# Banded self-attention, masked cross-attention and gated experts over 16 batches

A Trainium2 kernel in raw Bass, and a series of changes to it. Each change is traced through the code, then its result is given.

The kernel runs three phases on one core: self-attention over all 16 batches, cross-attention with one period per batch, and a loop over 18 experts. In cross-attention the sync engine loads context rows, masks and residuals, and the gpsimd engine builds biases and splits operands into a high and a low part. The tensor engine computes scores, transposes the probabilities, and forms the values and the projection in PSUM banks. The scalar engine takes exponentials and copies high parts, while the vector engine reduces scores and subtracts to get low parts. Counting semaphores order the engines, with most waits in cross-attention written as a count per batch plus an offset, and many buffers alternate between an even and an odd batch.

## The inputs

The reference program's inputs, by name, type and shape:

~~~text
x: float32 [16, 100, 128]
ctx_1024: float32 [16, 1444, 128]
mask_BxSxS2_bk1: bool [16, 100, 1444]
L0_attn_WQ: float32 [128, 128]
L0_attn_WK: float32 [128, 128]
L0_attn_WV: float32 [128, 128]
L0_xattn_W_Q: float32 [1024, 128]
L0_xattn_b_Q: float32 [1024]
L0_xattn_W_K: float32 [1024, 128]
L0_xattn_b_K: float32 [1024]
L0_xattn_W_V: float32 [1024, 128]
L0_xattn_b_V: float32 [1024]
L0_xattn_W_out: float32 [128, 1024]
L0_xattn_b_out: float32 [128]
L0_ffn_Wg: float32 [128, 16]
L0_ffn_W1: float32 [16, 128, 256]
L0_ffn_b1: float32 [16, 256]
L0_ffn_W11: float32 [16, 128, 256]
L0_ffn_b11: float32 [16, 256]
L0_ffn_W2: float32 [16, 256, 128]
L0_ffn_b2: float32 [16, 128]
L0_ffn_Ws1: float32 [128, 512]
L0_ffn_bs1: float32 [512]
L0_ffn_Ws11: float32 [128, 512]
L0_ffn_bs11: float32 [512]
L0_ffn_Ws2: float32 [512, 128]
L0_ffn_bs2: float32 [128]
~~~

## The kernel

This version passes the check below. Parts that the changes do not touch are left out, as marked.

~~~python
from contextlib import ExitStack
import concourse.bass as bass
from concourse import mybir
F32 = mybir.dt.float32
F32R = mybir.dt.float32r
U8 = mybir.dt.uint8
ALU = mybir.AluOpType
ACT = mybir.ActivationFunctionType
AX = mybir.AxisListType
NB, S, D = 16, 100, 128
SK = 1444
H, DK = 16, 64
NE, HID = 16, 256
NX = NE + 2
NTOK = NB * S
EPS = 1e-5
BAND = 64
LOWER, UPPER = BAND // 2, (BAND - 1) // 2
MASKED = -1e30
PAD = -3e38
CB = 4
NC = NB // CB
KT = 12
LASTK = SK - 11 * 128
SHIFT = 128 - LASTK - 4
CW = 362
SKP = 4 * CW
FT = 12
NT = FT + 1
QR = 128 // H
HALF = 64
NG = 6
WIDTH = [256] * 5 + [320]
KPB = [2] * 5 + [1]
STEPS = [(g, k) for g in range(NG) for k in range(0, KT, KPB[g])]
NSTEP = len(STEPS)
PSLOTS = 6
TSLOTS = 4
MSLOTS = 3
QROUNDS = H // 2
PREP = 3 + QROUNDS
def tiles_of(g):
    return [2 * g, 2 * g + 1] + ([FT] if g == NG - 1 else [])
def rows_of(t):
    return 128 if t < FT else HALF
def group_of(t):
    return min(t // 2, NG - 1)
def steps_to(g):
    return sum(gg <= g for gg, _ in STEPS)
# ... lines 50 to 64 left out
ORDER = period()
LENGTH = len(ORDER)
LAG = 3
def lagged(j, db):
    return (j - LAG, db) if j >= LAG else (j - LAG + NSTEP, db - 1)
# ... lines 70 to 89 left out
ROUNDS, GROUPS = shared_banks()
# ... lines 91 to 136 left out
def wait_apart(engine, sem, b, per, plus, passed):
    if not isinstance(b, int) or b * per + plus > 0:
        engine.wait_ge(sem, at(b, per, plus))
        if not isinstance(b, int):
            engine.sem_inc(passed, 1)
def at(b, per, plus):
    return b * per + plus
def decoder(nc, x, ctx_in, mask, wq_s, wk_s, wv_s, W_Q, b_Q, W_K, b_K, W_V, b_V, W_out, b_out,
            Wg, W1, b1, W11, b11, W2, b2, Ws1, bs1, Ws11, bs11, Ws2, bs2, out):
    with ExitStack() as whole:
        def psum_banks(n, name):
            return whole.enter_context(nc.psum_tensor(name, [128, n, 512], F32))
        def keep(name, shape, dt=F32):
            return whole.enter_context(nc.sbuf_tensor(name, shape, dt))
# ... lines 151 to 153 left out
        VO = keep("VO", [128, H, 2, D], F32R)
# ... lines 155 to 157 left out
        nat_in = whole.enter_context(nc.semaphore("nat_in"))
        x1_dram = nc.dram_tensor("x1_dram", (NB, S, D), F32, kind="Internal").ap()
        n2hi_dram = nc.dram_tensor("n2hi_dram", (NB, D, S), F32, kind="Internal").ap()
        n2lo_dram = nc.dram_tensor("n2lo_dram", (NB, D, S), F32, kind="Internal").ap()
        x2_dram = nc.dram_tensor("x2_dram", (NTOK, D), F32, kind="Internal").ap()
        self_attention(nc, x, wq_s, wk_s, wv_s, W_Q, b_Q, W_K, b_K, W_V, b_V, W_out, b_out,
                       banks, ident, A_hi, A_lo, VO, u, c_all,
                       x1_dram, n2hi_dram, n2lo_dram, ctx_in, nat, nat_in)
        cross_attention(nc, ctx_in, mask, banks, ident, A_hi, A_lo, VO, u, c_all,
                        x1_dram, n2hi_dram, n2lo_dram, x2_dram, nat, nat_in)
        experts(nc, Wg, W1, b1, W11, b11, W2, b2, Ws1, bs1, Ws11, bs11, Ws2, bs2,
                banks, ident, x2_dram, out)
class Chain:
    def __init__(self, engine, sem):
        self.engine, self.sem, self.count = engine, sem, 0
    def __call__(self, ins):
        ins.then_inc(self.sem, 1)
        self.count += 1
        self.engine.wait_ge(self.sem, self.count)
def load_ctx(sp, nat, ctx_b, nat_in):
    sp.dma_start(nat[:, 0:KT - 1, :], ctx_b[0:(KT - 1) * 128, :].rearrange("(t p) d -> p t d", p=128))\
        .then_inc(nat_in, 16)
    sp.dma_start(nat[SHIFT:SHIFT + LASTK, KT - 1, :], ctx_b[(KT - 1) * 128:SK, :]).then_inc(nat_in, 16)
def self_attention(nc, x, wq_s, wk_s, wv_s, W_Q, b_Q, W_K, b_K, W_V, b_V, W_out, b_out,
                   banks, ident, A_hi, A_lo, VO, u, c_all,
                   x1_dram, n2hi_dram, n2lo_dram, ctx_in, nat, nat_in):
    with ExitStack() as ctx:
        def sb(name, shape, dt=F32):
            return ctx.enter_context(nc.sbuf_tensor(name, shape, dt))
        def sem(name):
            return ctx.enter_context(nc.semaphore(name))
        xt = sb("xt", [S, NB, D])
# ... lines 190 to 240 left out
        R_SMALL, R_WOT, R_A, R_VO, R_CONST, R_C = 0, 1, 5, 9, 13, 14
        with nc.Block() as block:
            @block.sync
            def _(sp):
                for c in range(NC):
                    sp.dma_start(chunk(xt, c), x[c * CB:(c + 1) * CB].rearrange("b q d -> q b d"))\
                        .then_inc(x_in[c], 16)
                for t, w in ((wsq, wq_s), (wsk, wk_s), (wsv, wv_s)):
                    sp.dma_start(t[:, :], w).then_inc(self_in, 16)
                sp.wait_ge(nat_zeroed, 1)
                load_ctx(sp, nat, ctx_in[0], nat_in)
                for c in range(NC):
                    sp.wait_ge(x1_ready, c + 1)
                    sp.dma_start(x1_dram[c * CB:(c + 1) * CB].rearrange("b q d -> q b d"), chunk(xt, c))\
                        .then_inc(stored, 16)
                    sp.wait_ge(nT_lo, c + 1)
                    for t, w in ((n2hi, n2hi_dram), (n2lo, n2lo_dram)):
                        sp.dma_start(w[c * CB:(c + 1) * CB].rearrange("b d q -> d b q"),
                                     t[:, cols(c)].bitcast(F32).rearrange("p (b q) -> p b q", b=CB))\
                            .then_inc(stored, 16)
                sp.wait_ge(stored, 16 * 3 * NC)
            @block.gpsimd
            def _(pool):
                link = Chain(pool, pool_chain)
                link(pool.memset(ident[:, :], 0.0))
                pool.affine_select(out=ident[:, :], in_=ident[:, :], compare_op=ALU.not_equal, fill=1.0,
                                   base=0, pattern=[[-1, 128]], channel_multiplier=1).then_inc(consts, 1)
                link(pool.memset(band[:, :], float(D) ** -0.5))
                link(pool.affine_select(out=band[:, :], in_=band[:, :], compare_op=ALU.is_ge, fill=0.0,
                                        base=LOWER, pattern=[[1, S]], channel_multiplier=-1))
                pool.affine_select(out=band[:, :], in_=band[:, :], compare_op=ALU.is_ge, fill=0.0,
                                   base=UPPER, pattern=[[-1, S]], channel_multiplier=1).then_inc(consts, 1)
                pool.memset(ones[:, :], 1.0).then_inc(consts, 1)
                pool.memset(wpad[:, :], 0.0).then_inc(consts, 1)
                pool.memset(nat[:, KT - 1, :], 0.0).then_inc(nat_zeroed, 1)
                pool.wait_ge(wqk_in, 16 * 4)
                link(pool.tensor_tensor(bb[:, :], bQ[:, :], bK[:, :], ALU.mult))
                pool.tensor_copy(bbrep[:, :, :], bb[:, :].unsqueeze(1).to_broadcast([DK, QR, H]))\
                    .then_inc(bias_made, 1)
                pool.wait_ge(wv_in, 16 * 4)
                pool.tensor_copy(bVrep[:, :, :], bV[:, :].unsqueeze(2).to_broadcast([DK, H, S]))\
                    .then_inc(bias_made, 1)
            @block.scalar
            def _(act):
                for t, w in ((wQ, W_Q), (wK, W_K)):
                    act.dma_start(t[:, :, :], w.rearrange("(h j) d -> j h d", j=DK)).then_inc(wqk_in, 16)
                for t, w in ((bQ, b_Q), (bK, b_K)):
                    act.dma_start(t[:, :], w.rearrange("(h j) -> j h", j=DK), allow_slow_non_contiguous=True).then_inc(wqk_in, 16)
                act.dma_start(wo[:, :], W_out).then_inc(wv_in, 16)
                act.dma_start(wV[:, :, :], W_V.rearrange("(h j) d -> j h d", j=DK)).then_inc(wv_in, 16)
                act.dma_start(bV[:, :], b_V.rearrange("(h j) -> j h", j=DK), allow_slow_non_contiguous=True).then_inc(wv_in, 16)
                act.dma_start(bo[:, :], b_out.rearrange("(a d) -> a d", a=1)).then_inc(wv_in, 16)
                def std(n):
                    act.wait_ge(var_ready, n + 1)
                    act.activation(st[:, 3, (n % NC) * CB:(n % NC + 1) * CB],
                                   st[:, 2, (n % NC) * CB:(n % NC + 1) * CB], ACT.Sqrt).then_inc(std_ready, 1)
                for c in range(NC):
                    std(c)
                for c in range(NC):
                    act.wait_ge(xT_ready, c + 1)
                    act.copy(xnT[:, cols(c)], bank(c, width=CB * S)).then_inc(xT_copied, 1)
                def split_hi(n, r, dst, scale=1.0):
                    act.wait_ge(w_ready, r + 1)
                    act.activation(dst[:, 4 * n:4 * n + 4, :], bank(wbank(r), a=4), ACT.Copy, scale=scale)\
                        .then_inc(w_hi, 1)
                for n in range(4):
                    split_hi(n, R_A + n, A_hi[:, :, :], 0.125)
                for n in range(4):
                    split_hi(n, R_VO + n, VO[:, :, 0, :])
                for c in range(NC):
                    act.wait_ge(q_ready, c + 1)
                    act.copy(qT[:, cols(c)], bank(c, width=CB * S)).then_inc(q_copied, 1)
                for c in range(NC):
                    act.wait_ge(v_ready, c + 1)
                    act.copy(chunk(v, c), bank(c, S, a=CB)).then_inc(v_copied, 1)
                for c in range(NC):
                    act.wait_ge(s_shifted, c + 1)
                    act.activation(chunk(pr, c), chunk(pr, c), ACT.Exp).then_inc(s_exp, 1)
                for c in range(NC):
                    act.wait_ge(pT_ready, c + 1)
                    act.copy(chunk(prT, c), bank(c, S, CB * S, a=CB)).then_inc(pT_copied, 1)
                for c in range(NC):
                    std(NC + c)
                for c in range(NC):
                    act.wait_ge(nT_ready, c + 1)
                    act.copy(n2hi[:, cols(c)], bank(c, width=CB * S)).then_inc(nT_hi, 1)
            @block.vector
            def _(dve):
# ... lines 329 to 366 left out
                for n in range(4):
                    dve.wait_ge(w_hi, 4 + n + 1)
                    dve.tensor_tensor(VO[:, 4 * n:4 * n + 4, 1, :], bank(wbank(R_VO + n), a=4),
                                      VO[:, 4 * n:4 * n + 4, 0, :].bitcast(F32), ALU.subtract).then_inc(w_done, 1)
                dve.wait_ge(w_ready, R_CONST + 1)
                dve.tensor_copy(const_row[:, :], bank(wbank(R_CONST), S, D)).then_inc(w_done, 1)
# ... lines 373 to 517 left out
def cross_attention(nc, ctx_in, mask, banks, ident, A_hi, A_lo, VO, u, c_all,
                    x1_dram, n2hi_dram, n2lo_dram, x2_dram, nat, nat_in):
    with ExitStack() as ctx:
        def sb(name, shape, dt=F32):
            return ctx.enter_context(nc.sbuf_tensor(name, shape, dt))
        def sem(name):
            return ctx.enter_context(nc.semaphore(name))
        def pair(name, shape, dt=F32):
            return [sb(f"{name}{i}", shape, dt) for i in range(2)]
        ctx_hi, ctx_lo = pair("ctx_hi", [128, KT, D], F32R), pair("ctx_lo", [128, KT, D], F32R)
        ctxT_hi, ctxT_lo = pair("ctxT_hi", [128, SKP], F32R), pair("ctxT_lo", [128, SKP], F32R)
        qh, ql = pair("qh", [128, NT * 128], F32R), pair("ql", [128, NT * 128], F32R)
        qf = pair("qf", [128, 2, S])
        n2 = pair("n2", [128, 2, S], F32R)
        x1, x2 = pair("x1", [S, D]), pair("x2", [S, D])
        masks = [sb(f"mask{i}", [128, SK], U8) for i in range(MSLOTS)]
        mask_half = sb("mask_half", [HALF, SK], U8)
        bias = pair("bias", [128, SKP])
        probs = [sb(f"probs{i}", [128, SKP]) for i in range(PSLOTS)]
        probs_half = sb("probs_half", [HALF, SKP])
        pT_hi = [sb(f"pT_hi{i}", [128, 512], F32R) for i in range(TSLOTS)]
        pT_lo = [sb(f"pT_lo{i}", [128, 512], F32R) for i in range(TSLOTS)]
        oT_hi, oT_lo = sb("oT_hi", [128, S * H], F32R), sb("oT_lo", [128, S * H], F32R)
        c_cur = pair("c_cur", [128, NT])
        nmax = sb("nmax", [128, 2, PSLOTS + 1])
        rsum = sb("row_sum", [128, PSLOTS + 1])
        rinv = sb("row_inv", [128, PSLOTS + 1])
        zeroed = sem("zeroed")
        passed_sp, passed_pool, passed_dve = sem("passed_sp"), sem("passed_pool"), sem("passed_dve")
        rows_in = [sem("rows_in0"), sem("rows_in1")]
        x1_in = [sem("x1_in0"), sem("x1_in1")]
        mask_in = [sem(f"mask_in{i}") for i in range(MSLOTS)]
        mask_half_in = sem("mask_half_in")
        c_here = sem("c_here")
        ctx_split = sem("ctx_split")
        ctx_hi_made = sem("ctx_hi_made")
        bias_ready = sem("bias_ready")
# ... lines 555 to 557 left out
        values_done = sem("values_done")
        out_hi, out_lo = sem("out_hi"), sem("out_lo")
        prep_ready, prep_hi, prep_read = sem("prep_ready"), sem("prep_hi"), sem("prep_read")
        q_split = sem("q_split")
        qf_begun = sem("qf_begun")
        x2_begun = sem("x2_begun")
        proj_ready, x2_ready, x2_stored = sem("proj_ready"), sem("x2_ready"), sem("x2_stored")
        S_BANK, T_BANK, O_BANK = 0, 4, 6
        def out_bank(g):
            return O_BANK + g % 2
        def misc_bank(kind, r):
            return O_BANK + 1 - ROUNDS[kind, r][0] % 2
        def tslot(b_odd, j):
            return (NSTEP * b_odd + j) % TSLOTS
        def slot(t):
            return t % PSLOTS if t < FT else PSLOTS
        def prob(t):
            return probs[t % PSLOTS] if t < FT else probs_half
        def known(b):
            return isinstance(b, int)
        def here(b, db):
            return not known(b) or 0 <= b + db < NB
        def wait(engine, sem, b, per, plus):
            if not known(b) or b * per + plus > 0:
                engine.wait_ge(sem, at(b, per, plus))
        def periods(engine, emit):
            emit(-1, 1)
            emit(0, 0)
            with engine.Fori(1, NB - 2, 2) as b:
                emit(b, 1)
                emit(b + 1, 0)
            emit(NB - 1, 1)
            emit(NB, 0)
        with nc.Block() as block:
            @block.sync
            def _(sp):
                sp.wait_ge(zeroed, 2 * 3)
                def load_rows(b, odd):
                    for part, w in enumerate((n2hi_dram, n2lo_dram)):
                        wait_apart(sp, prep_ready, b, PREP, -PREP, passed_sp)
                        w_b = w[b] if known(b) else w[bass.ds(b, 1)].rearrange("a k d -> (a k) d")
                        sp.dma_start(n2[odd][:, part, :].bitcast(F32), w_b).then_inc(rows_in[odd], 16)
                    if known(b) and b == 0:
                        return
                    wait_apart(sp, ctx_split, b, 3, 0, passed_sp)
                    wait_apart(sp, prep_ready, b, PREP, 3 - PREP, passed_sp)
                    load_ctx(sp, nat, ctx_in[b] if known(b) else ctx_in[bass.ds(b, 1)].rearrange("a k d -> (a k) d"),
                             nat_in)
                def load_x1(b, odd):
                    x_b = x1_dram[b] if known(b) else x1_dram[bass.ds(b, 1)].rearrange("a k d -> (a k) d")
                    sp.dma_start(x1[odd][:, :], x_b).then_inc(x1_in[odd], 16)
                def load_mask(b, t):
                    q0, nq = t * QR, rows_of(t) // H
                    if known(b):
                        src = mask[b, q0:q0 + nq, :]
                    else:
                        src = mask[bass.ds(b, 1), q0:q0 + nq, :].rearrange("a q k -> (a q) k")
                    dst = masks[t % MSLOTS] if t < FT else mask_half
                    if t < FT:
                        before = t - MSLOTS + 1 if t >= MSLOTS else t - MSLOTS - 1 + 1
                        wait_apart(sp, bias_ready, b, NT, before, passed_sp)
                    else:
                        wait_apart(sp, bias_ready, b, NT, 0, passed_sp)
                    sp.dma_start(dst[:, :], src.unsqueeze(1).to_broadcast([nq, H, SK]))\
                        .then_inc(mask_in[t % MSLOTS] if t < FT else mask_half_in, 16)
                def emit(b, odd):
                    if here(b, 1):
                        load_rows(b + 1, 1 - odd)
                    if known(b) and b < 0:
                        load_x1(0, 0)
                    for t in range(NT):
                        if here(b, 0):
                            load_mask(b, t)
                        if t == 9 and here(b, -1):
                            wait_apart(sp, x2_ready, b, 1, 0, passed_sp)
                            dst = x2_dram[bass.ds((b - 1) * S, S), :] if not known(b) else \
                                x2_dram[(b - 1) * S:b * S, :]
                            sp.dma_start(dst, x2[1 - odd][:, :]).then_inc(x2_stored, 16)
                    if here(b, 0) and here(b, 1):
                        wait_apart(sp, x2_stored, b, 16, 0, passed_sp)
                        load_x1(b + 1, 1 - odd)
                periods(sp, emit)
                sp.wait_ge(x2_stored, 16 * NB)
            @block.gpsimd
            def _(pool):
                for i in range(2):
                    pool.memset(bias[i][:, SK:SKP], PAD).then_inc(zeroed, 1)
                    for t in (qh, ql):
                        pool.memset(t[i][:, S * H:NT * 128].bitcast(F32), 0.0).then_inc(zeroed, 1)
                order = pool_order()
                def emit(b, odd):
                    def make_bias(db, t):
                        i = odd if db == 0 else 1 - odd
                        n = rows_of(t)
                        if t == 0:
                            b_abs = b + db
                            wait(pool, bias_ready, b_abs, NT, -NT)
                            src = c_all[:, b_abs, :] if known(b_abs) else \
                                c_all[:, bass.ds(b_abs, 1), :].rearrange("p a t -> p (a t)")
                            pool.tensor_copy(c_cur[i][:, :], src).then_inc(c_here, 1)
                            wait(pool, c_here, b_abs, 1, 1)
                        if t < FT:
# ... lines 660 to 666 left out
                    for _, kind, db, j in order:
# ... lines 668 to 676 left out
                        elif kind == "split":
                            i = 1 - odd
                            part = slice(4 * j, 4 * j + 4)
                            if j == 0:
                                wait(pool, values_done, b + db, NSTEP, -NSTEP)
                                wait_apart(pool, nat_in, b + db, 32, 32, passed_pool)
                            pool.tensor_scalar(ctx_hi[i][:, part, :], nat[:, part, :], 1.0, 1.0, ALU.mult, ALU.mult)\
                                .then_inc(ctx_hi_made, 1)
                            wait(pool, ctx_hi_made, b + db, 3, j + 1)
                            pool.tensor_tensor(ctx_lo[i][:, part, :], nat[:, part, :],
                                               ctx_hi[i][:, part, :].bitcast(F32), ALU.subtract)\
                                .then_inc(ctx_split, 1)
                        elif kind == "prep":
                            i, n = 1 - odd, j - 3
                            wait(pool, prep_hi, b + db, PREP, j + 1)
                            dst = ql[i][:, 0:S * H].rearrange("p (q h) -> p h q", h=H)[:, 2 * n:2 * n + 2, :]
                            hi = qh[i][:, 0:S * H].rearrange("p (q h) -> p h q", h=H)[:, 2 * n:2 * n + 2, :]
                            pool.tensor_tensor(dst, qf[n % 2][:, :, :], hi.bitcast(F32), ALU.subtract)\
                                .then_inc(q_split, 1)
                def start():
                    pool.wait_ge(zeroed, 2 * 3)
                start()
                periods(pool, emit)
            @block.scalar
            def _(act):
                order = act_order()
                def emit(b, odd):
                    for _, kind, db, j in order:
                        if not here(b, db):
                            continue
                        i = odd if db == 0 else 1 - odd
                        if kind == "exp":
                            n, s = rows_of(j), slot(j)
                            wait(act, scores_taken, b + db, 2 * NT, 2 * j + 2)
                            act.activation(prob(j)[0:n, :], prob(j)[0:n, :], ACT.Exp,
                                           bias=nmax[0:n, 1, s:s + 1], scale=-1.0,
                                           accum_out=rsum[0:n, s:s + 1]).then_inc(exp_done, 1)
                        elif kind == "step":
                            g, _ = STEPS[j]
                            w = WIDTH[g] * KPB[g]
                            wait(act, turned, b + db, NSTEP, j + 1)
                            wait(act, values_done, b + db, NSTEP, j + 1 - TSLOTS)
                            act.copy(pT_hi[tslot(i, j)][:, 0:w], banks[:, T_BANK + j % 2, 0:w]).then_inc(turned_hi, 1)
                        elif kind == "out":
                            wait(act, values_done, b + db, NSTEP, steps_to(j))
                            wait(act, proj_ready, b + db, 1, 0)
                            cs = slice(256 * j, 256 * j + WIDTH[j])
                            act.copy(oT_hi[:, cs], banks[:, out_bank(j), 0:WIDTH[j]]).then_inc(out_hi, 1)
                        elif kind == "prep":
                            if j < 3:
                                wait(act, prep_ready, b + db, PREP, j + 1)
                                w = min(512, SKP - 512 * j)
                                src = banks[:, misc_bank(kind, j), 0:512]
                                if j == 2:
                                    act.copy(ctxT_hi[i][:, 1024:1408], src[:, 0:384])
                                    act.copy(ctxT_hi[i][:, 1408:SKP], src[:, 384 + SHIFT:512]).then_inc(prep_hi, 1)
                                else:
                                    act.copy(ctxT_hi[i][:, 512 * j:512 * j + w], src[:, 0:w]).then_inc(prep_hi, 1)
                            else:
                                wait(act, prep_read, b + db, PREP, j + 1)
                                n = j - 3
                                dst = qh[i][:, 0:S * H].rearrange("p (q h) -> p h q", h=H)[:, 2 * n:2 * n + 2, :]
                                act.copy(dst, qf[n % 2][:, :, :]).then_inc(prep_hi, 1)
                periods(act, emit)
            @block.vector
            def _(dve):
                order = dve_order()
                def emit(b, odd):
                    for _, kind, db, j in order:
# ... lines 746 to 748 left out
                        if kind == "score":
                            t, half = j // 2, j % 2
                            n, s = rows_of(t), slot(t)
                            if half == 0:
                                wait(dve, bias_ready, b + db, NT, t + 1)
# ... lines 754 to 765 left out
                            dve.tensor_tensor_reduce(
                                prob(t)[0:n, cs].rearrange("p (a k) -> p a k", a=2), src,
                                bias[(t + i) % 2][0:n, cs].rearrange("p (a k) -> p a k", a=2), -1.0, first,
                                ALU.add, ALU.min, nmax[0:n, half, s:s + 1]).then_inc(scores_taken, 1)
                        elif kind == "recip":
                            n, s = rows_of(j), slot(j)
                            wait(dve, exp_done, b + db, NT, j + 1)
                            dve.reciprocal(rinv[0:n, s:s + 1], rsum[0:n, s:s + 1]).then_inc(recip_done, 1)
                        elif kind == "step":
                            g, _ = STEPS[j]
                            w = WIDTH[g] * KPB[g]
                            wait(dve, turned_hi, b + db, NSTEP, j + 1)
                            dve.tensor_tensor(pT_lo[tslot(i, j)][:, 0:w], banks[:, T_BANK + j % 2, 0:w],
                                              pT_hi[tslot(i, j)][:, 0:w].bitcast(F32), ALU.subtract)\
                                .then_inc(turned_lo, 1)
                        elif kind == "out":
                            wait(dve, out_hi, b + db, NG, j + 1)
                            cs = slice(256 * j, 256 * j + WIDTH[j])
                            dve.tensor_tensor(oT_lo[:, cs], banks[:, out_bank(j), 0:WIDTH[j]], oT_hi[:, cs].bitcast(F32),
                                              ALU.subtract).then_inc(out_lo, 1)
                        elif kind == "prep":
                            src = banks[:, misc_bank(kind, j), 0:512]
                            if j < 3:
                                wait(dve, prep_hi, b + db, PREP, j + 1)
                                w = min(512, SKP - 512 * j)
                                if j == 2:
                                    dve.tensor_tensor(ctxT_lo[i][:, 1024:1408], src[:, 0:384],
                                                      ctxT_hi[i][:, 1024:1408].bitcast(F32), ALU.subtract)
                                    dve.tensor_tensor(ctxT_lo[i][:, 1408:SKP], src[:, 384 + SHIFT:512],
                                                      ctxT_hi[i][:, 1408:SKP].bitcast(F32), ALU.subtract)\
                                        .then_inc(prep_read, 1)
                                else:
                                    dve.tensor_tensor(ctxT_lo[i][:, 512 * j:512 * j + w], src[:, 0:w],
                                                      ctxT_hi[i][:, 512 * j:512 * j + w].bitcast(F32), ALU.subtract)\
                                        .then_inc(prep_read, 1)
                            else:
                                wait(dve, prep_ready, b + db, PREP, j + 1)
                                n = j - 3
                                wait(dve, q_split, b + db, QROUNDS, n - 1)
                                parts = src[:, 0:4 * S].rearrange("p (h a q) -> p a h q", h=2, a=2)
                                dve.tensor_tensor(qf[n % 2][:, :, :], parts[:, 0, :, :],
                                                  u[:, 2 * n:2 * n + 2].unsqueeze(2).to_broadcast([128, 2, S]),
# ... lines 808 to 811 left out
                        elif kind == "project":
                            wait(dve, proj_ready, b + db, 1, 1)
                            wait(dve, x1_in[i], b + db, 8, 8 if i else 16)
                            out_main, out_rest = (banks[0:S, misc_bank(kind, 0), n * D:(n + 1) * D] for n in range(2))
                            dve.tensor_tensor(x2[i][:, :], out_main, x1[i][:, :], ALU.add).then_inc(x2_begun, 1)
                            wait(dve, x2_begun, b + db, 1, 1)
                            dve.tensor_tensor(x2[i][:, :], out_rest, x2[i][:, :], ALU.add).then_inc(x2_ready, 1)
                periods(dve, emit)
            @block.tensor
            def _(pe):
                pe.wait_ge(zeroed, 2 * 3)
                def score(b, i, n):
                    t, half = n // 2, n % 2
                    rows = slice(t * 128, (t + 1) * 128)
                    if n == 0:
                        wait(pe, q_split, b, QROUNDS, QROUNDS)
                        wait(pe, prep_read, b, PREP, PREP)
                    wait(pe, scores_taken, b, 2 * NT, n - 1)
                    for qpart, kparts in ((qh[i], (ctxT_hi[i], ctxT_lo[i])), (ql[i], (ctxT_hi[i],))):
                        for kpart in kparts:
                            first = qpart is qh[i] and kpart is ctxT_hi[i]
                            for c in (2 * half, 2 * half + 1):
                                last = pe.matmul(banks[:, S_BANK + c, 0:CW], qpart[:, rows],
                                                 kpart[:, c * CW:(c + 1) * CW], start=first, stop=qpart is ql[i])
                    last.then_inc(scores_ready, 1)
                def turn(b, j):
                    g, k0 = STEPS[j]
                    if k0 == 0:
                        wait(pe, probs_ready, b, NT, tiles_of(g)[-1] + 1)
                    wait(pe, turned_lo, b, NSTEP, j - 1)
                    for kk in range(KPB[g]):
                        k = k0 + kk
                        c0 = k * 128 if k < KT - 1 else SKP - 128
                        for n, t in enumerate(tiles_of(g)):
                            r = rows_of(t)
                            at_col = kk * WIDTH[g] + n * 128
                            last = pe.transpose(banks[:, T_BANK + j % 2, at_col:at_col + r],
                                                prob(t)[0:r, c0:c0 + 128], ident[0:r, 0:r])
                    last.then_inc(turned, 1)
                def values(b, i, j):
                    g, k0 = STEPS[j]
                    w = WIDTH[g]
                    wait(pe, turned_lo, b, NSTEP, j + 1)
                    if k0 == 0:
                        wait(pe, out_lo, b, NG, g - 1)
                        kind, db, r = GROUPS[g]
                        if kind == "project":
# ... lines 859 to 873 left out
                def prep(b, i, r):
# ... lines 875 to 879 left out
                    if r < 3:
                        if r == 0:
                            wait(pe, nat_in, b, 32, 32)
                        for n in range(4):
                            last = pe.transpose(banks[:, bank, n * 128:(n + 1) * 128], nat[:, 4 * r + n, :], ident[:, :])
                    else:
                        if r == 3:
                            wait(pe, rows_in[i], b, 16, 16 if i else 32)
                        for k in range(2):
                            h = 2 * (r - 3) + k
                            dst = banks[:, bank, 2 * k * S:2 * (k + 1) * S]
                            pe.matmul(dst, A_hi[:, h, :], n2[i][:, :, :].rearrange("p a q -> p (a q)"),
                                      start=True, stop=False)
                            last = pe.matmul(dst[:, 0:S], A_lo[:, h, :], n2[i][:, 0, :], start=False, stop=True)
                    last.then_inc(prep_ready, 1)
                def project(b):
                    wait(pe, out_lo, b, NG, NG)
                    if known(b):
                        pe.wait_ge(prep_read, min(PREP * (b + 2), PREP * NB))
                    else:
                        wait(pe, prep_read, b, PREP, 2 * PREP)
                    both, main = (banks[0:S, misc_bank("project", 0), 0:w] for w in (2 * D, D))
                    for h in range(H):
                        last_head = h == H - 1
                        if not last_head:
                            pe.matmul(both, oT_hi[:, h:S * H:H], VO[:, h, :, :].rearrange("p a d -> p (a d)"),
                                      start=(h == 0), stop=False)
                        pe.matmul(main, oT_lo[:, h:S * H:H], VO[:, h, 0, :], start=False, stop=False)
                        if last_head:
                            pe.matmul(both, oT_hi[:, h:S * H:H], VO[:, h, :, :].rearrange("p a d -> p (a d)"),
                                      start=False, stop=True).then_inc(proj_ready, 1)
                def emit(b, odd):
                    for _, kind, db, j in ORDER:
                        if kind == "step":
                            jj, dd = lagged(j, db)
                            if here(b, dd):
                                values(b + dd, odd if dd % 2 == 0 else 1 - odd, jj)
                            if here(b, db):
                                turn(b + db, j)
# ... lines 919 to 927 left out
TT = (NTOK + 127) // 128
TPAD = TT * 128
TG = [slice(4 * g, min(4 * g + 4, TT)) for g in range((TT + 3) // 4)]
NTG = len(TG)
LASTROWS = NTOK - (TT - 1) * 128
CT = 400
UNITS = [(m, c) for c in range(NTOK // CT) for m in range(HID // 128)]
NU = len(UNITS)
def experts(nc, Wg, W1, b1, W11, b11, W2, b2, Ws1, bs1, Ws11, bs11, Ws2, bs2,
            banks, ident, x2_dram, out):
    with ExitStack() as ctx:
        def sb(name, shape, dt=F32):
            return ctx.enter_context(nc.sbuf_tensor(name, shape, dt))
        def sem(name):
            return ctx.enter_context(nc.semaphore(name))
        def pair(name, shape, dt=F32):
            return [sb(f"{name}{i}", shape, dt) for i in range(2)]
# ... lines 945 to 965 left out
        gates_dram = nc.dram_tensor("gates_dram", (NX, NTOK), F32, kind="Internal").ap()
# ... lines 967 to 989 left out
        def wait(engine, sem, e, per, plus):
            if not known(e) or e * per + plus > 0:
                engine.wait_ge(sem, at(e, per, plus))
# ... lines 993 to 1010 left out
        with nc.Block() as block:
            @block.sync
            def _(sp):
                for g in range(NTG - 1):
                    sp.dma_start(y[:, TG[g], :], x2_dram[tcols(g), :].rearrange("(t p) d -> p t d", p=128))\
                        .then_inc(e_x_in[g], 16)
                sp.dma_start(y[0:LASTROWS, TT - 1, :], x2_dram[(TT - 1) * 128:NTOK, :])\
                    .then_inc(e_x_in[NTG - 1], 16)
                def load(e, odd, a, b, c):
                    wait(sp, down_split, e, 1, -1)
                    for n, w in enumerate((a, b)):
                        sp.dma_start(w_raw[odd][:, n, :], w).then_inc(w_in[odd], 16)
                    sp.dma_start(w_raw[odd][:, 2, :].rearrange("p (m d) -> p m d", m=2),
                                 c.rearrange("(m p) d -> p m d", p=128)).then_inc(w_in[odd], 16)
                def load_gates(e, odd, row):
                    wait(sp, gated_done, e, NU, -NU)
                    sp.dma_start(gate_rows[odd][:, :], row.to_broadcast([128, NTOK])).then_inc(gates_in[odd], 16)
                load(0, 0, W1[0], W11[0], W2[0])
                load(1, 1, W1[1], W11[1], W2[1])
                sp.wait_ge(gates_stored, 16)
                for e in range(2):
                    load_gates(e, e, gates_dram[e:e + 1, :])
                with sp.Fori(2, NE - 1, 2) as e:
                    for odd in range(2):
                        one = bass.ds(e + odd, 1)
                        load(e + odd, odd, *(w[one].rearrange("a k d -> (a k) d") for w in (W1, W11, W2)))
                        load_gates(e + odd, odd, gates_dram[one, :])
                for n in range(2):
                    cs = slice(n * HID, (n + 1) * HID)
                    load(NE + n, n, Ws1[:, cs], Ws11[:, cs], Ws2[cs, :])
                    load_gates(NE + n, n, gates_dram[NE + n:NE + n + 1, :])
                for g in range(NTG):
                    sp.wait_ge(y_added, g + 1)
                    if g < NTG - 1:
                        sp.dma_start(out[tcols(g), :].rearrange("(t p) d -> p t d", p=128), y[:, TG[g], :])\
                            .then_inc(e_stored, 16)
                    else:
                        sp.dma_start(out[(TT - 1) * 128:NTOK, :], y[0:LASTROWS, TT - 1, :]).then_inc(e_stored, 16)
                sp.wait_ge(e_stored, 16 * NTG)
            @block.gpsimd
            def _(pool):
                for n in range(NE):
                    pool.memset(order16[:, n:n + 1], float(NE - n)).then_inc(e_consts, 1)
                pool.memset(gates[:, :, NE:NX], 1.0).then_inc(e_consts, 1)
                def emit(e, odd):
                    if known(e) and e == NX:
                        return
                    wait(pool, gates_in[odd], e, 8, 8 + (8 if odd == 0 else 0))
                    for n, (m, c) in enumerate(UNITS):
                        wait(pool, hid_done, e, NU, n + 1)
                        wait(pool, hlo_done, e, NU, n - 3)
                        pool.tensor_tensor(gated[:, n % 4, :], hid[n % 2][:, :],
                                           gate_rows[odd][:, c * CT:(c + 1) * CT], ALU.mult).then_inc(gated_done, 1)
                turns(pool, emit)
            @block.scalar
            def _(act):
# ... lines 1067 to 1077 left out
                def split_up(e, odd):
                    wait(act, w_in[odd], e, 24, 24 + (24 if odd == 0 else 0))
                    wait(act, ab_ready, e, NU, -NU)
                    act.copy(w_hi[odd][:, 0:2, :], w_raw[odd][:, 0:2, :]).then_inc(up_hi, 1)
                def split_down(e, odd):
                    wait(act, out_done, e, NTG, -NTG)
                    act.copy(w_hi[odd][:, 2, :], w_raw[odd][:, 2, :]).then_inc(down_hi, 1)
                std(0)
                for g in range(NTG):
                    if g + 1 < NTG:
                        std(g + 1)
                    act.wait_ge(tT_ready, g + 1)
                    act.copy(t_hi[:, tcols(g)], bank(g, width=128 * ntiles(g))).then_inc(tT_hi, 1)
                split_up(0, 0)
                act.wait_ge(b_ready, 1)
                act.copy(b_cols[:, :, :], bank(7, width=4 * NX, a=2)).then_inc(b_copied, 1)
                act.wait_ge(g_diff, 1)
                act.activation(top[:, 3, :], top[:, 2, :], ACT.Exp).then_inc(g_exp, 1)
                for g in range(NTG):
                    act.wait_ge(gT_ready, g + 1)
                    act.copy(gatesT[:, tcols(g)], bank(g, NX, 128 * ntiles(g))).then_inc(gT_copied, 1)
                act.wait_ge(gT_copied, NTG)
                act.dma_start(gates_dram[:, :], gatesT[:, 0:NTOK]).then_inc(gates_stored, 16)
                def emit(e, odd):
                    for n in range(NU):
                        if behind(e, odd, n):
# ... lines 1104 to 1106 left out
                            if bn == 0:
                                wait(act, out_done, be, NTG, -NTG)
                            act.copy(h_hi[bodd][:, m, c * CT:(c + 1) * CT], gated[:, bn % 4, :]).then_inc(hhi_done, 1)
                        if known(e) and e == NX:
                            continue
# ... lines 1112 to 1123 left out
                for g in range(0, NTG, 2):
                    act.wait_ge(out_done, (NX - 1) * NTG + g + 1)
                    act.copy(yT[:, g * CT:(g + 1) * CT], bank(4 + g, width=CT)).then_inc(out_copied, 1)
            @block.vector
            def _(dve):
# ... lines 1129 to 1302 left out
_INS = ["x", "ctx_1024", "mask_BxSxS2_bk1", "L0_attn_WQ", "L0_attn_WK", "L0_attn_WV",
# ... lines 1304 to 1307 left out
def kernel(**inputs):
# ... lines 1309 to 1314 left out
    for name in _INS:
        a = _np.ascontiguousarray(inputs[name])
        arrays[f"in_{name}"] = a
        args.append(nc.dram_tensor(f"in_{name}", a.shape, _mybir.dt.from_np(a.dtype), kind="ExternalInput").ap())
    res = nc.dram_tensor("out_0", (NTOK, D), F32, kind="ExternalOutput").ap()
# ... lines 1320 to 1323 left out
~~~

## The check

Each version is built for the chip and then run in the instruction-level simulator with its race detector on. The run must end, and the outputs must be finite and agree with the reference within bounds. A version can fail by a data race (a PSUM bank conflict among them), a semaphore race, a deadlock, NaN or inf, wrong values, a read of memory that it has not written, or a refusal by the build. The simulator fills memory that was never written with NaN and refuses most reads of bytes that still belong to an earlier tile.

## Change 1, to the kernel above

This one passes the check and is taken as given; a later change starts from it.

~~~diff
--- before.py
+++ after.py
@@ -565,6 +565,9 @@
         S_BANK, T_BANK, O_BANK = 0, 4, 6
         def out_bank(g):
             return O_BANK + g % 2
+        def by_head(t, g):
+            q0 = 256 * g // H
+            return t[:, :].rearrange("p (h q) -> p h q", h=H)[:, :, q0:q0 + WIDTH[g] // H]
         def misc_bank(kind, r):
             return O_BANK + 1 - ROUNDS[kind, r][0] % 2
         def tslot(b_odd, j):
~~~

## Change 2, on top of change 1

~~~diff
--- before.py
+++ after.py
@@ -534,7 +534,7 @@
         mask_half = sb("mask_half", [HALF, SK], U8)
         bias = pair("bias", [128, SKP])
         probs = [sb(f"probs{i}", [128, SKP]) for i in range(PSLOTS)]
-        probs_half = sb("probs_half", [HALF, SKP])
+        probs_half = sb("probs_half", [128, SKP])
         pT_hi = [sb(f"pT_hi{i}", [128, 512], F32R) for i in range(TSLOTS)]
         pT_lo = [sb(f"pT_lo{i}", [128, 512], F32R) for i in range(TSLOTS)]
         oT_hi, oT_lo = sb("oT_hi", [128, S * H], F32R), sb("oT_lo", [128, S * H], F32R)
@@ -594,7 +594,7 @@
         with nc.Block() as block:
             @block.sync
             def _(sp):
-                sp.wait_ge(zeroed, 2 * 3)
+                sp.wait_ge(zeroed, 2 * 3 + 1)
                 def load_rows(b, odd):
                     for part, w in enumerate((n2hi_dram, n2lo_dram)):
                         wait_apart(sp, prep_ready, b, PREP, -PREP, passed_sp)
@@ -643,6 +643,7 @@
                 sp.wait_ge(x2_stored, 16 * NB)
             @block.gpsimd
             def _(pool):
+                pool.memset(probs_half[:, :], 0.0).then_inc(zeroed, 1)
                 for i in range(2):
                     pool.memset(bias[i][:, SK:SKP], PAD).then_inc(zeroed, 1)
                     for t in (qh, ql):
@@ -697,7 +698,7 @@
                             pool.tensor_tensor(dst, qf[n % 2][:, :, :], hi.bitcast(F32), ALU.subtract)\
                                 .then_inc(q_split, 1)
                 def start():
-                    pool.wait_ge(zeroed, 2 * 3)
+                    pool.wait_ge(zeroed, 2 * 3 + 1)
                 start()
                 periods(pool, emit)
             @block.scalar
@@ -723,8 +724,8 @@
                         elif kind == "out":
                             wait(act, values_done, b + db, NSTEP, steps_to(j))
                             wait(act, proj_ready, b + db, 1, 0)
-                            cs = slice(256 * j, 256 * j + WIDTH[j])
-                            act.copy(oT_hi[:, cs], banks[:, out_bank(j), 0:WIDTH[j]]).then_inc(out_hi, 1)
+                            act.copy(by_head(oT_hi, j), banks[:, out_bank(j), 0:WIDTH[j]]
+                                     .rearrange("p (q h) -> p h q", h=H)).then_inc(out_hi, 1)
                         elif kind == "prep":
                             if j < 3:
                                 wait(act, prep_ready, b + db, PREP, j + 1)
@@ -783,8 +784,8 @@
                                 .then_inc(turned_lo, 1)
                         elif kind == "out":
                             wait(dve, out_hi, b + db, NG, j + 1)
-                            cs = slice(256 * j, 256 * j + WIDTH[j])
-                            dve.tensor_tensor(oT_lo[:, cs], banks[:, out_bank(j), 0:WIDTH[j]], oT_hi[:, cs].bitcast(F32),
+                            dve.tensor_tensor(by_head(oT_lo, j), banks[:, out_bank(j), 0:WIDTH[j]]
+                                              .rearrange("p (q h) -> p h q", h=H), by_head(oT_hi, j).bitcast(F32),
                                               ALU.subtract).then_inc(out_lo, 1)
                         elif kind == "prep":
                             src = banks[:, misc_bank(kind, j), 0:512]
@@ -822,7 +823,7 @@
                 periods(dve, emit)
             @block.tensor
             def _(pe):
-                pe.wait_ge(zeroed, 2 * 3)
+                pe.wait_ge(zeroed, 2 * 3 + 1)
                 def score(b, i, n):
                     t, half = n // 2, n % 2
                     rows = slice(t * 128, (t + 1) * 128)
@@ -846,10 +847,9 @@
                         k = k0 + kk
                         c0 = k * 128 if k < KT - 1 else SKP - 128
                         for n, t in enumerate(tiles_of(g)):
-                            r = rows_of(t)
                             at_col = kk * WIDTH[g] + n * 128
-                            last = pe.transpose(banks[:, T_BANK + j % 2, at_col:at_col + r],
-                                                prob(t)[0:r, c0:c0 + 128], ident[0:r, 0:r])
+                            last = pe.transpose(banks[:, T_BANK + j % 2, at_col:at_col + 128],
+                                                prob(t)[:, c0:c0 + 128], ident[:, :])
                     last.then_inc(turned, 1)
                 def values(b, i, j):
                     g, k0 = STEPS[j]
@@ -905,11 +905,11 @@
                     for h in range(H):
                         last_head = h == H - 1
                         if not last_head:
-                            pe.matmul(both, oT_hi[:, h:S * H:H], VO[:, h, :, :].rearrange("p a d -> p (a d)"),
+                            pe.matmul(both, oT_hi[:, h * S:(h + 1) * S], VO[:, h, :, :].rearrange("p a d -> p (a d)"),
                                       start=(h == 0), stop=False)
-                        pe.matmul(main, oT_lo[:, h:S * H:H], VO[:, h, 0, :], start=False, stop=False)
+                        pe.matmul(main, oT_lo[:, h * S:(h + 1) * S], VO[:, h, 0, :], start=False, stop=False)
                         if last_head:
-                            pe.matmul(both, oT_hi[:, h:S * H:H], VO[:, h, :, :].rearrange("p a d -> p (a d)"),
+                            pe.matmul(both, oT_hi[:, h * S:(h + 1) * S], VO[:, h, :, :].rearrange("p a d -> p (a d)"),
                                       start=False, stop=True).then_inc(proj_ready, 1)
                 def emit(b, odd):
                     for _, kind, db, j in ORDER:
~~~

The change stores oT_hi and oT_lo head by head, and widens probs_half to 128 zeroed partitions so that every transpose is full size. Two things are to be checked: whether by_head puts each group's columns where project reads h * S:(h + 1) * S, and whether partitions 64 to 127 of probs_half are zero, with that memset ordered before every other access to the buffer.

`rearrange("p (h q) -> p h q", h=H)` cuts the S * H = 1600 columns into 16 blocks of 100, and `q0 = 256 * g // H` is 16g. Groups 0 to 4 take 16 queries each; group 5 takes 320 / 16 = 20, queries 80 to 99. The source view `"p (q h) -> p h q"` reads a bank whose columns run query by query with 16 heads each, the row order of the mask load's `[nq, H, SK]`. Query q of head h therefore lands in column 100h + q, and `h * S:(h + 1) * S` is head h.

The new memset zeroes all 128 partitions. For t = 12 the score reduction writes `prob(t)[0:n` and the Exp writes `prob(j)[0:n`, both with n = 64, so in the printed code partitions 64 to 127 stay zero.

There are 1 + 2 * 3 = 7 increments of `zeroed`, and the tensor engine waits for seven. The vector engine waits on `bias_ready` for a bias built after `start()`, which also waits for seven; the Exp waits on `scores_taken`. In group 5 the transposes now end at column 384 of 512, and the copies read 0:320.

Verdict: it passes the check.

Result: the version passed the check.

## Change 3, on top of change 2

~~~diff
--- before.py
+++ after.py
@@ -847,9 +847,10 @@
                         k = k0 + kk
                         c0 = k * 128 if k < KT - 1 else SKP - 128
                         for n, t in enumerate(tiles_of(g)):
+                            r = rows_of(t)
                             at_col = kk * WIDTH[g] + n * 128
-                            last = pe.transpose(banks[:, T_BANK + j % 2, at_col:at_col + 128],
-                                                prob(t)[:, c0:c0 + 128], ident[:, :])
+                            last = pe.transpose(banks[:, T_BANK + j % 2, at_col:at_col + r],
+                                                prob(t)[0:r, c0:c0 + 128], ident[0:r, 0:r])
                     last.then_inc(turned, 1)
                 def values(b, i, j):
                     g, k0 = STEPS[j]
@@ -905,11 +906,11 @@
                     for h in range(H):
                         last_head = h == H - 1
                         if not last_head:
-                            pe.matmul(both, oT_hi[:, h * S:(h + 1) * S], VO[:, h, :, :].rearrange("p a d -> p (a d)"),
+                            pe.matmul(both, oT_hi[:, h:S * H:H], VO[:, h, :, :].rearrange("p a d -> p (a d)"),
                                       start=(h == 0), stop=False)
-                        pe.matmul(main, oT_lo[:, h * S:(h + 1) * S], VO[:, h, 0, :], start=False, stop=False)
+                        pe.matmul(main, oT_lo[:, h:S * H:H], VO[:, h, 0, :], start=False, stop=False)
                         if last_head:
-                            pe.matmul(both, oT_hi[:, h * S:(h + 1) * S], VO[:, h, :, :].rearrange("p a d -> p (a d)"),
+                            pe.matmul(both, oT_hi[:, h:S * H:H], VO[:, h, :, :].rearrange("p a d -> p (a d)"),
                                       start=False, stop=True).then_inc(proj_ready, 1)
                 def emit(b, odd):
                     for _, kind, db, j in ORDER:
~~~

The change returns the transposes in turn to rows_of(t) rows and the slices of oT_hi and oT_lo in project to a stride of H, leaving the by_head writes in place. Two things are to be checked: whether the transposes write every bank column that the pT_hi and pT_lo copies read, and whether h:S * H:H selects head h in the layout that by_head writes.

For group 5, `tiles_of(g)` is tiles 10, 11 and 12, with 128, 128 and 64 rows. The transposes write bank columns 0:128, 128:256 and 256:320, and the pT_hi and pT_lo copies read `0:w` with w = 320. The other groups write four pieces of 128, which fill 0:512. Every column read has been written.

`by_head` views oT_hi and oT_lo as `"p (h q) -> p h q"` with 16 blocks of 100 columns, so column c holds head c // 100 and query c % 100. In `project`, `oT_hi[:, h:S * H:H]` takes columns h, h + 16, h + 32 and so on, and output row q gets column 16q + h.

For h = 0 and q = 7 that is column 112, which holds head 1, query 12, yet it is multiplied with `VO[:, 0, :, :]`. For h = 1 and q = 0 it is column 1, head 0, query 1, multiplied with head 1's VO. All 1600 columns are written, so the sums are finite, but they mix queries and heads, and the attention output added to x1 is wrong.

Verdict: it gives wrong values.

Result: the version gave wrong values.

~~~text
output 0 (16, 100, 128): relative error 9.048e-01 (under 2e-2 is asked for); farthest at (5, 56, 9): -5.662041187286377 for 39.442665100097656
~~~

## Change 4, on top of change 2

~~~diff
--- before.py
+++ after.py
@@ -698,7 +698,7 @@
                             pool.tensor_tensor(dst, qf[n % 2][:, :, :], hi.bitcast(F32), ALU.subtract)\
                                 .then_inc(q_split, 1)
                 def start():
-                    pool.wait_ge(zeroed, 2 * 3 + 1)
+                    pool.wait_ge(zeroed, 2 * 3)
                 start()
                 periods(pool, emit)
             @block.scalar
~~~

The change lowers the count of zeroed that the gpsimd engine awaits in start from seven to six, while seven memsets still increment it. Two things are to be checked: whether the memsets that bias_ready must cover for the vector engine are complete at a count of six, and whether the last memset, on ql[1], is ordered before every access to those columns by another wait.

The gpsimd queue issues seven memsets in this order: probs_half, bias[0], qh[0], ql[0], bias[1], qh[1], ql[1]. The Trainium skill, "GPSIMD Engine Reference", says a core starts the next instruction once it has finished its share, and an instruction completes when all eight cores are done. Completion therefore follows this order, and a count of six means the first six. The PAD columns of both bias buffers are second and fifth, and probs_half is first. `make_bias` runs only after `start()`, so a vector engine that has passed `bias_ready` meets finished PAD columns and a zeroed probs_half.

The seventh memset covers `ql[1][:, S * H:NT * 128]`, columns 1600 to 1663. On the gpsimd engine, the prep branch writes only `ql[i][:, 0:S * H]`, columns 0 to 1599. The reader of the tail is the score matmul `qpart[:, rows]` for t = 12, rows 1536:1664. It sits behind `pe.wait_ge(zeroed, 2 * 3 + 1)`, which needs all seven, so no access meets an unfinished memset.

Verdict: it passes the check.

Result: the version passed the check.

## Change 5, on top of change 2

~~~diff
--- before.py
+++ after.py
@@ -594,7 +594,7 @@
         with nc.Block() as block:
             @block.sync
             def _(sp):
-                sp.wait_ge(zeroed, 2 * 3 + 1)
+                sp.wait_ge(zeroed, 2 * 3)
                 def load_rows(b, odd):
                     for part, w in enumerate((n2hi_dram, n2lo_dram)):
                         wait_apart(sp, prep_ready, b, PREP, -PREP, passed_sp)
~~~

The change lowers the count of zeroed that the sync engine awaits at the start of cross_attention from seven to six. Two things are to be checked: whether the DMAs that the sync engine issues touch no bytes written by a memset that may still be running, and whether every reader of the last memset's columns, in ql[1], is still ordered after it.

After its wait on `zeroed`, the sync engine issues DMAs that write n2, nat, x1, masks and mask_half in SBUF, and one that reads x2 into x2_dram. The seven memsets write probs_half, columns SK:SKP of bias[0] and bias[1], and columns S * H:NT * 128 of qh and ql. These are separate tensors, so no byte is shared, whichever memset is still running when the sync engine goes on.

The last memset in the gpsimd queue is the one on ql[1], columns 1600 to 1663. The Trainium skill, "GPSIMD Engine Reference", has each core finish its share of an instruction before it starts the next, so six increments mean that the first six memsets are done and one possible set of increments meets the wait.

The score matmul reads the ql[1] tail as `qpart[:, rows]` for t = 12, behind `pe.wait_ge(zeroed, 2 * 3 + 1)`. The gpsimd engine keeps `pool.wait_ge(zeroed, 2 * 3 + 1)` and its prep branch writes `ql[i][:, 0:S * H]`, which leaves out the tail. Seven increments meet both waits, so each reader stays ordered.

Verdict: it passes the check.

Result: the version passed the check.
